# A change to a kernel

A Trainium2 kernel in raw Bass. Each change is traced through the code before it is run; then its result is given, and at the end why.

## The inputs

From the reference program:

~~~python
kernel_name = 'mk_xattn_ffn_d1_seqx_r8_828e6c'
~~~

The reference program's inputs, by name, type and shape:

~~~text
x: float32 [64, 128, 128]
ctx_768: float32 [64, 77, 96]
L0_xattn_q_w: float32 [128, 128]
L0_xattn_q_b: float32 [128]
L0_xattn_kv_w: float32 [96, 256]
L0_xattn_kv_b: float32 [256]
L0_xattn_proj_w: float32 [128, 128]
L0_xattn_proj_b: float32 [128]
L0_ffn_gamma: float32 [128]
L0_ffn_beta: float32 [128]
L0_ffn_router_w: float32 [8, 128]
L0_ffn_W1: float32 [8, 128, 512]
L0_ffn_W2: float32 [8, 512, 128]
~~~

## The kernel

This version passes the check below.

~~~python
from contextlib import ExitStack
import concourse.bass as bass
from concourse import mybir
F = mybir.dt.float32
R = mybir.dt.float32r
U32 = mybir.dt.uint32
ALU = mybir.AluOpType
ACT = mybir.ActivationFunctionType
AX = mybir.AxisListType
NB, S, D = 64, 128, 128
CS, CD = 77, 96
H, HD = 16, 8
E, FF = 8, 512
NC = NB // 4
TC = 4 * S
KC = 4 * CS
SCALE = float(HD) ** -0.5
EPS = 1e-5
TEMP = 1.5
class Queue:
    def __init__(self, sems):
        self.items, self.sems, self.seen = [], sems, {}
    def wait(self, name, value):
        if value > self.seen.get(name, 0):
            self.seen[name] = value
            self.items.append((name, value))
    def do(self, fn, sem=None, n=1):
        self.items.append((fn, sem, n))
        if sem is not None:
            self.sems.count[sem] = self.sems.count.get(sem, 0) + n
    def emit(self, eng):
        for it in self.items:
            if isinstance(it[0], str):
                eng.wait_ge(self.sems[it[0]], it[1])
            else:
                ins = it[0](eng)
                if it[1] is not None:
                    ins.then_inc(self.sems[it[1]], it[2])
class Sems:
    def __init__(self, nc, ctx):
        self.nc, self.ctx, self.count, self.made = nc, ctx, {}, {}
    def __getitem__(self, name):
        if name not in self.made:
            self.made[name] = self.ctx.enter_context(self.nc.semaphore("s_" + name))
        return self.made[name]
class Banks:
    def __init__(self, name, tiles):
        self.name, self.tiles, self.n = name, tiles, 0
    def take(self, q):
        k = self.n
        self.n += 1
        slot, use = k % len(self.tiles), k // len(self.tiles)
        q.wait(f"{self.name}{slot}", use)
        return self.tiles[slot], f"{self.name}{slot}"
class InOrder(Banks):
    def take(self, q):
        k = self.n
        self.n += 1
        q.wait(self.name, k - len(self.tiles) + 1)
        return self.tiles[k % len(self.tiles)], self.name
def xattn_moe(nc, x, ctx_in, qw, qb, kw, kb, vw, vb, pw, pb, gam, bet, rwT, W1, W2, ident, sel, one24, iota, out):
    st = ExitStack()
    with st:
        sems = Sems(nc, st)
        pe, act, dve, pool, sp = (Queue(sems) for _ in range(5))
        def sbt(ctx, name, shape, dt=F):
            return ctx.enter_context(nc.sbuf_tensor(name, shape, dt))
        xres = nc.dram_tensor("xres", (NC, 128, 512), F, kind="Internal").ap()
        wsc = nc.dram_tensor("wsc", (NC, 32, 128), F, kind="Internal").ap()
        xnT = sbt(st, "xnT", [128, NC * TC])
        idf = sbt(st, "idf", [128, 128])
        sa = ExitStack()
        nm_ = [0]
        def A(shape, dt=F, n=1):
            nm_[0] += 1
            ts = [sbt(sa, f"a{nm_[0]}_{i}", shape, dt) for i in range(n)]
            return ts[0] if n == 1 else ts
        selr = A([128, 16, 128], R)
        qwh, qwl, rwh, rwl = (A([128, 128], R) for _ in range(4))
        kwh, kwl = (A([CD, 128], R) for _ in range(2))
        vwf = A([CD, 128])
        pwf = A([128, 128])
        vbb = A([CS, 128])
        pbb = A([128, 128])
        cols = A([128, 8])
        iot = A([128, 4, 8])
        nhalf = A([128, 4])
        xin = A([128, 4, 128], F, 4)
        cin = A([CS, 4, CD], F, 3)
        xh = A([128, 4, 128], F, 2)
        xTh = A([128, TC], R)
        xTl = A([128, TC], R)
        cf = A([CD, KC], F, 2)
        ch, cl = A([CD, KC], R), A([CD, KC], R)
        qf = A([128, TC])
        qh, ql = A([128, TC], R), A([128, TC], R)
        kf = A([128, KC])
        kh, kl = A([128, KC], R), A([128, KC], R)
        qc = A([128, 4, 4, S], R, 2)
        kc = A([128, 4, 4, CS], R, 2)
        qd = A([128, 2, 4, 4, S], R, 2)
        kd = A([128, 2, 4, 4, CS], R, 2)
        v9 = A([CS, 4 * H, 9], F, 2)
        P = A([CS, 4 * S], F, 4)
        mx = A([128, 16], F, 2)
        nm = A([16, 128], R, 2)
        osb = A([128, 4, 128], F, 2)
        rd = A([128, 16], F, 2)
        on = A([128, 128], F, 2)
        oT = A([128, 128], F, 2)
        x1 = A([128, 4, 128], F, 3)
        hh = A([128, 4, 128], F, 2)
        zz = A([128, 4, 128], F, 2)
        xr = A([128, 4, 128], F, 2)
        stg, wst = zz, hh[0]
        bst = A([128, 3, 4, 6])
        mv = A([128, 3, 4, 2], F, 2)
        rs = A([128, 3, 4], F, 2)
        ve = A([128, 3, 4], F, 2)
        zh, zl = A([128, TC], R), A([128, TC], R)
        lg = A([8, TC])
        sm = A([128, 4, 4, 8], F, 2)
        s4 = A([128, 3, 4], F, 2)
        m8 = A([128, 4, 8], F, 2)
        i8 = A([128, 4, 8], U32, 2)
        if8 = A([128, 4, 8], F, 2)
        wd = A([128, 4, 8], F, 2)
        wts = A([32, 128], F, 2)
        pa = ExitStack()
        def pt(ctx, name, n):
            return [ctx.enter_context(nc.psum_tensor(f"{name}{i}", [128, 512], F)) for i in range(n)]
        misc, bS, bT = Banks("misc", pt(pa, "pm", 2)), Banks("bS", pt(pa, "ps", 2)), Banks("bT", pt(pa, "pt", 2))
        bO = Banks("bO", pt(pa, "po", 2))
        def load(dst, src, sem):
            sp.do(lambda e: e.dma_start(dst, src), sem, 16)
        load(idf[:, :], ident, "ld_id")
        for t, (dst, src) in enumerate(((wst[:, 0, :], qw), (wst[0:CD, 1, :], kw), (wst[:, 2, 0:8], rwT), (vwf[:, :], vw),
                                        (pwf[:, :], pw), (vbb[:, :], vb), (pbb[:, :], pb), (cols[:, 0:1], qb),
                                        (cols[:, 1:2], kb), (cols[:, 2:3], gam), (cols[:, 3:4], bet),
                                        (cols[:, 4:5], one24), (iot[:, :, :], iota))):
            load(dst, src, "ld_w")
        n_ldw = sems.count["ld_w"]
        dve.do(lambda e: e.memset(nhalf[:, :], -0.5), "c_nh")
        for i in range(2):
            dve.do(lambda e, i=i: e.memset(v9[i][:, :, :], 1.0), "c_v9")
            dve.do(lambda e, i=i: e.memset(osb[i][:, :, :], 0.0), "c_z")
        for i in range(2):
            pool.do(lambda e, i=i: e.memset(kd[i][:, :, :, :, :].bitcast(F), 0.0), "c_kd")
        for i in range(2):
            pool.do(lambda e, i=i: e.memset(qd[i][:, :, :, :, :].bitcast(F), 0.0), "c_qd")
            dve.do(lambda e, i=i: e.memset(bO.tiles[i][:, :], 0.0), "c_o")
        dve.do(lambda e: e.memset(rwh[:, :].bitcast(F), 0.0), "c_rw")
        dve.do(lambda e: e.memset(rwl[:, :].bitcast(F), 0.0), "c_rw")
        dve.wait("ld_w", n_ldw)
        dve.wait("c_rw", 2)
        dve.do(lambda e: e.tensor_scalar(cols[:, 0:1], cols[:, 0:1], SCALE, None, ALU.mult), "c_qb")
        for hi, src, k in ((qwh[:, :], wst[:, 0, :], "qw"), (kwh[:, :], wst[0:CD, 1, :], "kw"), (rwh[:, 0:8], wst[:, 2, 0:8], "rw")):
            dve.do(lambda e, hi=hi, src=src: e.tensor_copy(hi, src), "c_hi")
        dve.wait("c_hi", 3)
        for hi, lo, src in ((qwh[:, :], qwl[:, :], wst[:, 0, :]), (kwh[:, :], kwl[:, :], wst[0:CD, 1, :]),
                            (rwh[:, 0:8], rwl[:, 0:8], wst[:, 2, 0:8])):
            dve.do(lambda e, hi=hi, lo=lo, src=src: e.tensor_tensor(lo, src, hi.bitcast(F), ALU.subtract), "c_lo")
        for g in range(4):
            if g >= 2:
                sp.wait("c_sel", g - 1)
            load(stg[g % 2][:, :, :], sel[:, 4 * g:4 * g + 4, :], f"ld_sel{g % 2}")
            act.wait(f"ld_sel{g % 2}", 16 * (g // 2 + 1))
            act.do(lambda e, g=g: e.copy(selr[:, 4 * g:4 * g + 4, :], stg[g % 2][:, :, :]), "c_sel")
        done = {}
        def LX(c):
            if c >= 4:
                sp.wait(*done[("x1", 4 * (c - 4) + 3)])
            load(xin[c % 4][:, :, :], x[4 * c:4 * c + 4].rearrange("b n d -> n b d"), f"lx{c % 4}")
            if c >= 3:
                sp.wait("cT", c - 2)
            load(cin[c % 3][:, :, :], ctx_in[4 * c:4 * c + 4].rearrange("b m d -> m b d"), f"lc{c % 3}")
        def norm_stats(c, k, src):
            b = c % 2
            def stats():
                if c >= 1:
                    dve.wait(f"mv{k}", 4 * c)
                for i in range(4):
                    dve.do(lambda e, i=i: e.bn_stats(bst[:, k, i, :], src[:, i, :]), f"bst{k}")
            def aggr():
                dve.wait(f"bst{k}", 4 * c + 4)
                if c >= 2:
                    dve.wait(f"rs{k}", c - 1)
                for i in range(4):
                    dve.do(lambda e, i=i: e.bn_aggr(mv[b][:, k, i, :], bst[:, k, i, :]), f"mv{k}")
                pool.wait("c_nh", 1)
                pool.wait(f"mv{k}", 4 * c + 4)
                pool.do(lambda e: e.tensor_scalar(ve[b][:, k, :], mv[b][:, k, :, 1], EPS, None, ALU.add), f"ve{k}")
                pool.wait(f"ve{k}", c + 1)
                pool.do(lambda e: e.tensor_tensor(rs[b][:, k, :], ve[b][:, k, :], nhalf[:, :], ALU.pow), f"rs{k}")
            return [stats, aggr, None, None, None]
        def norm_apply(c, k, dst, src, sem):
            b = c % 2
            dve.wait(f"rs{k}", c + 1)
            for i in range(4):
                dve.do(lambda e, i=i: e.tensor_scalar(dst[:, i, :], src[:, i, :], mv[b][:, k, i, 0:1], rs[b][:, k, i:i + 1],
                                                      ALU.subtract, ALU.mult), sem)
        def LN1(c):
            steps = norm_stats(c, 0, xin[c % 4])
            return [lambda: dve.wait(f"lx{c % 4}", 16 * (c // 4 + 1)) or steps[0]()] + steps[1:]
        def XH(c):
            if c >= 2:
                dve.wait("xT", c - 1)
            norm_apply(c, 0, xh[c % 2], xin[c % 4], "xh")
        def XP(c):
            pool.wait("ld_w", n_ldw)
            pool.wait("xh", 4 * c + 4)
            for i in range(4):
                pool.do(lambda e, i=i: e.tensor_tensor(xin[c % 4][:, i, :], xin[c % 4][:, i, :], pbb[:, :], ALU.add), "xp")
        def XT(c):
            pe.wait("ld_id", 16)
            pe.wait("xh", 4 * c + 4)
            t, s = misc.take(pe)
            for i in range(4):
                pe.do(lambda e, i=i: e.transpose(t[:, i * 128:(i + 1) * 128], xh[c % 2][:, i, :], idf[:, :]),
                      "xT" if i == 3 else None)
            act.wait("xT", c + 1)
            act.wait("q", c)
            act.do(lambda e: e.copy(xTh[:, :], t[:, :]), "xTh")
            dve.wait("xTh", c + 1)
            dve.do(lambda e: e.tensor_tensor(xTl[:, :], t[:, :], xTh[:, :].bitcast(F), ALU.subtract), s)
            done[("xTl", c)] = (s, sems.count[s])
        def three(pe, out, w, xs, sem):
            (wh, wl), (xh_, xl) = w, xs
            pe.do(lambda e: e.matmul(out, wl, xh_, start=True, stop=False))
            pe.do(lambda e: e.matmul(out, wh, xh_, start=False, stop=False))
            pe.do(lambda e: e.matmul(out, wh, xl, start=False, stop=True), sem)
        def QP(c):
            pe.wait("c_lo", 3)
            pe.wait(*done[("xTl", c)])
            t, s = misc.take(pe)
            three(pe, t[:, :], (qwh[:, :], qwl[:, :]), (xTh[:, :], xTl[:, :]), "q")
            act.wait("c_qb", 1)
            act.wait("q", c + 1)
            act.wait("ql", c)
            act.do(lambda e: e.activation(qf[:, :], t[:, :], ACT.Identity, bias=cols[:, 0:1], scale=SCALE), s)
            done[("qf", c)] = (s, sems.count[s])
        def QH(c):
            dve.wait(*done[("qf", c)])
            dve.wait("qc", 4 * c)
            dve.do(lambda e: e.tensor_copy(qh[:, :], qf[:, :]), "qh")
        def QL(c):
            dve.wait("qh", c + 1)
            dve.do(lambda e: e.tensor_tensor(ql[:, :], qf[:, :], qh[:, :].bitcast(F), ALU.subtract), "ql")
        def CT(c):
            pe.wait(f"lc{c % 3}", 16 * (c // 3 + 1))
            t, s = misc.take(pe)
            for i in range(4):
                pe.do(lambda e, i=i: e.transpose(t[0:CD, i * CS:(i + 1) * CS], cin[c % 3][:, i, :], idf[0:CS, 0:CS]),
                      "cT" if i == 3 else None)
            act.wait("cT", c + 1)
            if c >= 2:
                act.wait("v", c - 1)
            act.do(lambda e: e.copy(cf[c % 2][:, :], t[0:CD, 0:KC]), s)
            done[("cf", c)] = (s, sems.count[s])
        def CH(c):
            dve.wait(*done[("cf", c)])
            dve.wait("k", c)
            dve.do(lambda e: e.tensor_copy(ch[:, :], cf[c % 2][:, :]), "ch")
        def CL(c):
            dve.wait("ch", c + 1)
            dve.do(lambda e: e.tensor_tensor(cl[:, :], cf[c % 2][:, :], ch[:, :].bitcast(F), ALU.subtract), "cl")
        def KP(c):
            pe.wait("cl", c + 1)
            t, s = misc.take(pe)
            three(pe, t[:, 0:KC], (kwh[:, :], kwl[:, :]), (ch[:, :], cl[:, :]), "k")
            act.wait("k", c + 1)
            act.wait("kl", c)
            act.do(lambda e: e.activation(kf[:, :], t[:, 0:KC], ACT.Identity, bias=cols[:, 1:2]), s)
            done[("kf", c)] = (s, sems.count[s])
        def KH(c):
            dve.wait(*done[("kf", c)])
            dve.wait("kc", 4 * c)
            dve.do(lambda e: e.tensor_copy(kh[:, :], kf[:, :]), "kh")
        def KL(c):
            dve.wait("kh", c + 1)
            dve.do(lambda e: e.tensor_tensor(kl[:, :], kf[:, :], kh[:, :].bitcast(F), ALU.subtract), "kl")
        def QC(c, g):
            pe.wait("c_sel", 4)
            pe.wait("ql", c + 1)
            t, s = misc.take(pe)
            pe.do(lambda e: e.matmul(t[:, :], selr[:, g, :], qh[:, :], start=True, stop=False))
            pe.do(lambda e: e.matmul(t[:, :], selr[:, 4 + g, :], ql[:, :], start=False, stop=True), "qc")
            q = act if g % 2 else dve
            q.wait("qc", 4 * c + g + 1)
            if c >= 2:
                q.wait("S", 16 * (c - 1))
                for p in (2 * c - 4, 2 * c - 3):
                    q.wait(f"qd{p % 2}", 64 * (p // 2 + 1))
            v = t[:, :].rearrange("p (i n) -> p i n", i=4)
            if g % 2:
                q.do(lambda e: e.copy(qc[c % 2][:, :, g, :], v), s)
            else:
                q.do(lambda e: e.tensor_copy(qc[c % 2][:, :, g, :], v), s)
            done[("qc", c, g)] = (s, sems.count[s])
        def KCOMB(c, g):
            pe.wait("c_sel", 4)
            pe.wait("kl", c + 1)
            t, s = misc.take(pe)
            pe.do(lambda e: e.matmul(t[:, 0:KC], selr[:, 8 + g, :], kh[:, :], start=True, stop=False))
            pe.do(lambda e: e.matmul(t[:, 0:KC], selr[:, 12 + g, :], kl[:, :], start=False, stop=True), "kc")
            act.wait("kc", 4 * c + g + 1)
            if c >= 2:
                act.wait("T", 16 * (c - 1))
                for p in (2 * c - 4, 2 * c - 3):
                    act.wait(f"kd{p % 2}", 64 * (p // 2 + 1))
            act.do(lambda e: e.activation(kc[c % 2][:, :, g, :], t[:, 0:KC].rearrange("p (i n) -> p i n", i=4), ACT.Identity,
                                          bias=cols[:, 4:5]), s)
            done[("kc", c, g)] = (s, sems.count[s])
        def VP(c):
            pe.wait("ld_w", n_ldw)
            t, s = misc.take(pe)
            for i in range(4):
                pe.do(lambda e, i=i: e.matmul(t[0:CS, i * 128:(i + 1) * 128], cf[c % 2][:, i * CS:(i + 1) * CS], vwf[:, :],
                                              start=True, stop=True), "v" if i == 3 else None)
            dve.wait("v", c + 1)
            dve.wait("c_v9", 2)
            if c >= 2:
                dve.wait("Og", 16 * (c - 1))
            for i in range(4):
                dve.do(lambda e, i=i: e.tensor_tensor(v9[c % 2][:, i * H:(i + 1) * H, 0:8],
                                                      t[0:CS, i * 128:(i + 1) * 128].rearrange("p (h d) -> p h d", h=H),
                                                      vbb[:, :].rearrange("p (h d) -> p h d", h=H), ALU.add),
                       s if i == 3 else "v9")
            done[("v", c)] = (s, sems.count[s])
        def KD(p):
            c, i, s = p // 2, 2 * (p % 2), p % 2
            for g in range(4):
                sp.wait(*done[("kc", c, g)])
            sp.wait("c_kd", 2)
            if p >= 2:
                sp.wait("S", 8 * (p - 1))
            for j in range(4):
                load(kd[s][32 * j:32 * j + 32, :, :, j, :].rearrange("p i g m -> p (i g) m").bitcast(F),
                     kc[c % 2][32 * j:32 * j + 32, i:i + 2, :, :].rearrange("p i g m -> p (i g) m").bitcast(F), f"kd{s}")
        def QD(p):
            c, i, s = p // 2, 2 * (p % 2), p % 2
            for g in range(4):
                sp.wait(*done[("qc", c, g)])
            sp.wait("c_qd", 2)
            if p >= 2:
                sp.wait("T", 8 * (p - 1))
            for j in range(4):
                load(qd[s][32 * j:32 * j + 32, :, :, j, :].rearrange("p i g m -> p (i g) m").bitcast(F),
                     qc[c % 2][32 * j:32 * j + 32, i:i + 2, :, :].rearrange("p i g m -> p (i g) m").bitcast(F), f"qd{s}")
        def SC(b, g):
            c, i, p = b // 4, b % 4, b // 2
            pe.wait(*done[("qc", c, g)])
            pe.wait(f"kd{p % 2}", 64 * (p // 2 + 1))
            t, f = bS.take(pe)
            pe.do(lambda e: e.matmul(t[:, 0:KC], qc[c % 2][:, i, g, :], kd[p % 2][:, b % 2, g, :, :], start=True, stop=True), "S")
            dve.wait("S", 4 * b + g + 1)
            if b >= 2:
                dve.wait("mT", b - 1)
            dve.do(lambda e: e.tensor_reduce(mx[b % 2][:, 4 * g:4 * g + 4], t[:, 0:KC].rearrange("p (j m) -> p j m", j=4),
                                             AX.X, ALU.max, negate=True), f)
            done[("mx", b, g)] = (f, sems.count[f])
        def MT(b):
            p = b // 2
            for g in range(4):
                pe.wait(*done[("mx", b, g)])
            t, f = misc.take(pe)
            pe.do(lambda e: e.transpose(t[0:16, 0:128], mx[b % 2][:, :], idf[:, :]), "mT")
            act.wait("mT", b + 1)
            if b >= 2:
                act.wait(f"nm{b % 2}", 16 * (b // 2))
            act.do(lambda e: e.copy(nm[b % 2][:, :], t[0:16, 0:128]), f)
            sp.wait(f, sems.count[f])
            sp.wait(f"qd{p % 2}", 64 * (p // 2 + 1))
            load(qd[p % 2][24:25, b % 2, :, :, :].rearrange("p g j n -> p (g j) n").bitcast(F), nm[b % 2][:, :].bitcast(F), f"nm{b % 2}")
        def ST(b, g):
            c, i, p, k = b // 4, b % 4, b // 2, 4 * b + g
            pe.wait(f"nm{b % 2}", 16 * (b // 2 + 1))
            t, f = bT.take(pe)
            pe.do(lambda e: e.matmul(t[0:CS, :], kc[c % 2][:, i, g, :], qd[p % 2][:, b % 2, g, :, :], start=True, stop=True), "T")
            act.wait("T", k + 1)
            if k >= 4:
                act.wait("Og", k - 3)
            act.do(lambda e: e.activation(P[k % 4][:, :], t[0:CS, :], ACT.Exp), f)
            done[("p", b, g)] = (f, sems.count[f])
        def PV(b, g):
            c, i, k = b // 4, b % 4, 4 * b + g
            pe.wait(*done[("v", c)])
            pe.wait("c_o", 2)
            pe.wait(*done[("p", b, g)])
            if g == 0:
                PV.t, PV.f = bO.take(pe)
            t, f = PV.t, PV.f
            for j in range(4):
                pe.do(lambda e, j=j: e.matmul(t[32 * j:32 * j + 9, g * 128:(g + 1) * 128], v9[c % 2][:, i * H + 4 * g + j, :],
                                              P[k % 4][:, j * S:(j + 1) * S], start=True, stop=True),
                      "Og" if j == 3 else None)
            if g == 3:
                act.wait("Og", k + 1)
                if b >= 2:
                    act.wait("oX", b - 1)
                act.wait("c_z", 2)
                act.do(lambda e: e.copy(osb[b % 2][:, :, :], t[:, :]), f)
                done[("osb", b)] = (f, sems.count[f])
        def OT(b):
            pe.wait(*done[("osb", b)])
            t, f = misc.take(pe)
            for g in range(4):
                pe.do(lambda e, g=g: e.transpose(t[:, g * 128:(g + 1) * 128], osb[b % 2][:, g, :], idf[:, :]),
                      "oX" if g == 3 else None)
            v = t[:, :].rearrange("p (h r) -> p h r", r=32)
            dve.wait("oX", b + 1)
            if b >= 2:
                dve.wait(done[("on", b - 2)][0], done[("on", b - 2)][1])
            dve.do(lambda e: e.reciprocal(rd[b % 2][:, :], v[:, :, 8]), "rd")
            dve.wait("rd", b + 1)
            if b >= 2:
                dve.wait("onT", b - 1)
            dve.do(lambda e: e.tensor_tensor(on[b % 2][:, :].rearrange("p (h d) -> p h d", d=8), v[:, :, 0:8],
                                             rd[b % 2][:, :].unsqueeze(2).to_broadcast([128, 16, 8]), ALU.mult), f)
            done[("on", b)] = (f, sems.count[f])
        def ONT(b):
            pe.wait(*done[("on", b)])
            t, f = misc.take(pe)
            pe.do(lambda e: e.transpose(t[:, 0:128], on[b % 2][:, :], idf[:, :]), "onT")
            act.wait("onT", b + 1)
            if b >= 2:
                act.wait("pr", b - 1)
            act.do(lambda e: e.copy(oT[b % 2][:, :], t[:, 0:128]), f)
            done[("oT", b)] = (f, sems.count[f])
        def PR(b):
            c, i = b // 4, b % 4
            pe.wait(*done[("oT", b)])
            t, f = misc.take(pe)
            pe.do(lambda e: e.matmul(t[:, 0:128], oT[b % 2][:, :], pwf[:, :], start=True, stop=True), "pr")
            dve.wait("pr", b + 1)
            dve.wait("xp", 4 * c + 4)
            if c >= 3:
                dve.wait("xr", 4 * (c - 2))
            dve.do(lambda e: e.tensor_tensor(x1[c % 3][:, i, :], t[:, 0:128], xin[c % 4][:, i, :], ALU.add), f)
            done[("x1", b)] = (f, sems.count[f])
        def N2(c):
            steps = norm_stats(c, 1, x1[c % 3])
            def first():
                for b in range(4 * c, 4 * c + 4):
                    dve.wait(*done[("x1", b)])
                steps[0]()
            def apply():
                dve.wait("c_lo", 3)
                if c >= 2:
                    dve.wait("xr", 4 * (c - 1))
                norm_apply(c, 1, hh[c % 2], x1[c % 3], "hh")
            return [first] + steps[1:] + [apply]
        def XR(c):
            pool.wait("hh", 4 * c + 4)
            if c >= 2:
                pool.wait(f"sx{c % 2}", 16 * (c // 2))
            for i in range(4):
                pool.do(lambda e, i=i: e.tensor_tensor(xr[c % 2][:, i, :], x1[c % 3][:, i, :], hh[c % 2][:, i, :], ALU.add), "xr")
            sp.wait("xr", 4 * c + 4)
            load(xres[c], xr[c % 2][:, :, :].rearrange("p a b -> p (a b)"), f"sx{c % 2}")
        def N3(c):
            steps = norm_stats(c, 2, hh[c % 2])
            def apply():
                dve.wait("c_sel", 4)
                if c >= 2:
                    dve.wait("zT", c - 1)
                norm_apply(c, 2, zz[c % 2], hh[c % 2], "zz")
            return [lambda: dve.wait("hh", 4 * c + 4) or steps[0]()] + steps[1:] + [apply]
        def ZT(c):
            pe.wait("zz", 4 * c + 4)
            t, f = misc.take(pe)
            for i in range(4):
                pe.do(lambda e, i=i: e.transpose(t[:, i * 128:(i + 1) * 128], zz[c % 2][:, i, :], idf[:, :]),
                      "zT" if i == 3 else None)
            act.wait("zT", c + 1)
            act.do(lambda e: e.activation(xnT[:, c * TC:(c + 1) * TC], t[:, :], ACT.Identity, bias=cols[:, 3:4],
                                          scale=cols[:, 2:3]), f)
            done[("xn", c)] = (f, sems.count[f])
        def ZH(c):
            dve.wait(*done[("xn", c)])
            dve.wait("rt", c)
            dve.do(lambda e: e.tensor_copy(zh[:, :], xnT[:, c * TC:(c + 1) * TC]), "zh")
        def ZL(c):
            dve.wait("zh", c + 1)
            dve.do(lambda e: e.tensor_tensor(zl[:, :], xnT[:, c * TC:(c + 1) * TC], zh[:, :].bitcast(F), ALU.subtract), "zl")
        def RT(c):
            pe.wait("zl", c + 1)
            t, f = misc.take(pe)
            three(pe, t[:, :], (rwh[:, :], rwl[:, :]), (zh[:, :], zl[:, :]), "rt")
            act.wait("rt", c + 1)
            act.wait("lT", c)
            act.do(lambda e: e.copy(lg[:, :], t[0:8, :]), f)
            done[("lg", c)] = (f, sems.count[f])
        def LT(c):
            b = c % 2
            pe.wait(*done[("lg", c)])
            t, f = misc.take(pe)
            for i in range(4):
                pe.do(lambda e, i=i: e.transpose(t[:, i * 8:(i + 1) * 8], lg[:, i * 128:(i + 1) * 128], idf[0:8, 0:8]),
                      "lT" if i == 3 else None)
            v = t[:, 0:32].rearrange("p (i e) -> p i e", e=8)
            dve.wait("lT", c + 1)
            dve.do(lambda e: e.tensor_reduce(s4[b][:, 0, :], v, AX.X, ALU.max), "r1")
            done[("lgt", c)] = (v, f)
        def LS(c):
            b = c % 2
            v, f = done[("lgt", c)]
            dve.wait("r1", c + 1)
            dve.do(lambda e: e.tensor_tensor(sm[b][:, 0, :, :], v, s4[b][:, 0, :].unsqueeze(2).to_broadcast([128, 4, 8]),
                                             ALU.subtract), f)
            act.wait(f, sems.count[f])
            act.do(lambda e: e.activation(sm[b][:, 1, :, :], sm[b][:, 0, :, :], ACT.Exp, scale=1.0 / TEMP), "r2")
        def TOP(c):
            b = c % 2
            s_, r_ = sm[b], s4[b]
            def total():
                dve.wait("r2", c + 1)
                dve.do(lambda e: e.tensor_reduce(r_[:, 1, :], s_[:, 1, :, :], AX.X, ALU.add), "r3")
            def inverse():
                dve.wait("r3", c + 1)
                dve.do(lambda e: e.reciprocal(r_[:, 2, :], r_[:, 1, :]), "r4")
            def probs():
                dve.wait("r4", c + 1)
                dve.do(lambda e: e.tensor_tensor(s_[:, 2, :, :], s_[:, 1, :, :],
                                                 r_[:, 2, :].unsqueeze(2).to_broadcast([128, 4, 8]), ALU.mult), "r5")
            def sort():
                dve.wait("r5", c + 1)
                for i in range(4):
                    dve.do(lambda e, i=i: e.max(m8[b][:, i, :], s_[:, 2, i, :]), "r6")
            def index():
                dve.wait("r6", 4 * c + 4)
                for i in range(4):
                    dve.do(lambda e, i=i: e.max_index(i8[b][:, i, :], m8[b][:, i, :], s_[:, 2, i, :]), "r7")
            def floats():
                dve.wait("r7", 4 * c + 4)
                dve.do(lambda e: e.tensor_copy(if8[b][:, :, :], i8[b][:, :, :]), "r8")
            def equal():
                dve.wait("r8", c + 1)
                for k in range(2):
                    dve.do(lambda e, k=k: e.tensor_tensor(s_[:, 3 * k, :, :], iot[:, :, :],
                                                          if8[b][:, :, k].unsqueeze(2).to_broadcast([128, 4, 8]),
                                                          ALU.is_equal), "r9")
            def either():
                dve.wait("r9", 2 * c + 2)
                dve.do(lambda e: e.tensor_tensor(s_[:, 0, :, :], s_[:, 0, :, :], s_[:, 3, :, :], ALU.add), "r10")
            def weights():
                dve.wait("r10", c + 1)
                if c >= 2:
                    dve.wait("wT", c - 1)
                dve.do(lambda e: e.tensor_tensor(wd[b][:, :, :], s_[:, 0, :, :], s_[:, 2, :, :], ALU.mult), "wd")
            return [total, inverse, probs, sort, index, floats, equal, either, weights]
        def WT(c):
            b = c % 2
            pe.wait("wd", c + 1)
            t, f = misc.take(pe)
            pe.do(lambda e: e.transpose(t[0:32, 0:128], wd[b][:, :, :].rearrange("p a b -> p (a b)"), idf[:, :]), "wT")
            act.wait("wT", c + 1)
            if c >= 2:
                act.wait(f"sw{b}", 16 * (c // 2))
            act.do(lambda e: e.copy(wts[b][:, :], t[0:32, 0:128]), f)
            sp.wait(f, sems.count[f])
            load(wsc[c], wts[b][:, :], f"sw{b}")
        def at(c, *fns):
            return [lambda fn=fn: fn(c) for fn in fns] if 0 <= c < NC else []
        def front(c0, i):
            c, n = c0 + 1, c0 + 2
            if i == 0:
                return at(c, XH, CT, XT, CH, XP, CL)
            if i == 1:
                return at(c, KP, QP) + at(n, LX) + at(c, KH, KL, QH, QL)
            two = lambda *gs: [(lambda g=g: KCOMB(c, g)) if k == "k" else (lambda g=g: QC(c, g)) for k, g in gs] if 0 <= c < NC else []
            if i == 2:
                return two(("k", 0), ("k", 1), ("k", 2), ("k", 3), ("q", 0), ("q", 1))
            return two(("q", 2), ("q", 3)) + at(c, VP) + (LN1(n) if 0 <= n < NC else [])
        tail = []
        ok = lambda b: 0 <= b < NB
        for t in range(-8, NB + 14):
            c0, i = divmod(t, 4)
            if i == 0 and 0 <= c0 - 2 < NC:
                c = c0 - 2
                tail += N2(c) + N3(c) + at(c, XR, ZT) + [None] + at(c, ZH, ZL, RT) + [None] + at(c, LT, LS) + [None] + TOP(c) + at(c, WT)
            near = front(c0, i)
            steps = []
            if t % 2 == 1 and ok(t + 1):
                KD((t + 1) // 2)
            if t % 2 == 0 and ok(t):
                steps.append(lambda: QD(t // 2))
            u, v = t - 2, t - 3
            for g in range(4):
                if ok(t):
                    steps.append(lambda g=g: SC(t, g))
                if ok(u):
                    steps.append(lambda g=g: ST(u, g))
                if g < 2 and ok(v):
                    steps.append(lambda g=g: PV(v, g + 2))
                if g >= 2 and ok(u):
                    steps.append(lambda g=g: PV(u, g - 2))
                if g == 2 and ok(v):
                    steps.append(lambda: OT(v))
            if ok(v):
                steps.append(lambda: ONT(v))
            if ok(t):
                steps.append(lambda: MT(t))
            if ok(v):
                steps.append(lambda: PR(v))
            n = max(len(steps), 1)
            fed = 0
            for k in range(n):
                if k < len(steps):
                    steps[k]()
                while near and fed < len(near) * (k + 1) // n:
                    f_ = near[fed]
                    fed += 1
                    if f_:
                        f_()
                if tail and (i or k > n // 2):
                    f_ = tail.pop(0)
                    if f_:
                        f_()
            for f_ in near[fed:]:
                if f_:
                    f_()
        for f_ in tail:
            if f_:
                f_()
        endA = {k: v for k, v in sems.count.items() if v}
        sa.close()
        pa.close()
        sb_, pb_ = ExitStack(), ExitStack()
        nb = [0]
        def Bt(shape, dt=F, n=1):
            nb[0] += 1
            ts = [sbt(sb_, f"b{nb[0]}_{i}", shape, dt) for i in range(n)]
            return ts[0] if n == 1 else ts
        w1h, w1l, w2h, w2l = (Bt([128, E, 512], R) for _ in range(4))
        wraw = Bt([128, 2, 512], F, 2)
        gh, gl = Bt([128, TC], R, 2), Bt([128, TC], R, 2)
        sf, sh, sl = Bt([128, TC], F, 3), Bt([128, TC], R, 6), Bt([128, TC], R, 6)
        wb = Bt([128, TC], F, 4)
        ty = Bt([128, TC], F, 2)
        acc = Bt([128, TC], F, 2)
        xo = Bt([128, TC], F, 2)
        oo = Bt([128, TC], F, 2)
        bH, bY, bF = Banks("bH", pt(pb_, "qh", 4)), InOrder("yw", pt(pb_, "qy", 2)), InOrder("oo", pt(pb_, "qf", 1))
        for q in (pe, act, dve, sp):
            for k, v in endA.items():
                q.wait(k, v)
        W2v = W2.rearrange("e (k p) d -> e p k d", p=128)
        def WL(e_):
            s = e_ % 2
            if e_ >= 2:
                sp.wait("wlo", 2 * (e_ - 1))
            load(wraw[s][:, 0, :], W1[e_], f"wr{s}")
            load(wraw[s][:, 1, :].rearrange("p (k d) -> p k d", k=4), W2v[e_], f"wr{s}")
        def WS(e_):
            s = e_ % 2
            dve.wait(f"wr{s}", 32 * (e_ // 2 + 1))
            for hi, k in ((w1h, 0), (w2h, 1)):
                dve.do(lambda e, hi=hi, k=k: e.tensor_copy(hi[:, e_, :], wraw[s][:, k, :]), "whi")
            dve.wait("whi", 2 * e_ + 2)
            for hi, lo, k in ((w1h, w1l, 0), (w2h, w2l, 1)):
                dve.do(lambda e, hi=hi, lo=lo, k=k: e.tensor_tensor(lo[:, e_, :], wraw[s][:, k, :], hi[:, e_, :].bitcast(F),
                                                                  ALU.subtract), "wlo")
        def GP(c):
            s = c % 2
            if c >= 2:
                dve.wait("M1", 32 * (c - 1))
            dve.do(lambda e: e.tensor_copy(gh[s][:, :], xnT[:, c * TC:(c + 1) * TC]), "gh")
            dve.wait("gh", c + 1)
            dve.do(lambda e: e.tensor_tensor(gl[s][:, :], xnT[:, c * TC:(c + 1) * TC], gh[s][:, :].bitcast(F), ALU.subtract), "gl")
        def WB(u):
            c, e_, s = u // E, u % E, u % 4
            if u >= 4:
                sp.wait("yw", u - 3)
            src = wsc[c].rearrange("(t e) n -> e t n", t=4)[e_].partition_broadcast(128)
            load(wb[s][:, :].rearrange("p (t n) -> p t n", t=4), src, f"wb{s}")
        def M1(u, f):
            c, e_, k = u // E, u % E, 4 * u + f
            pe.wait("wlo", 2 * min(u + 1, E))
            pe.wait("gl", c + 1)
            t, s = bH.take(pe)
            fs = slice(f * 128, (f + 1) * 128)
            three(pe, t[:, :], (w1h[:, e_, fs], w1l[:, e_, fs]), (gh[c % 2][:, :], gl[c % 2][:, :]), "M1")
            act.wait("M1", k + 1)
            if k >= 3:
                act.wait("sl", k - 2)
            act.do(lambda e: e.activation(sf[k % 3][:, :], t[:, :], ACT.Silu), "sf")
            if k >= 6:
                act.wait("M2", k - 5)
            act.do(lambda e: e.activation(sh[k % 6][:, :], t[:, :], ACT.Silu), s)
            dve.wait("sf", k + 1)
            dve.wait(s, sems.count[s])
            if k >= 6:
                dve.wait("M2", k - 5)
            dve.do(lambda e: e.tensor_tensor(sl[k % 6][:, :], sf[k % 3][:, :], sh[k % 6][:, :].bitcast(F), ALU.subtract), "sl")
        def M2(u, f):
            c, e_, k = u // E, u % E, 4 * u + f
            pe.wait("sl", k + 1)
            if f == 0:
                M2.t, _ = bY.take(pe)
            t = M2.t
            fs = slice(f * 128, (f + 1) * 128)
            pe.do(lambda e: e.matmul(t[:, :], w2l[:, e_, fs], sh[k % 6][:, :], start=(f == 0), stop=False))
            pe.do(lambda e: e.matmul(t[:, :], w2h[:, e_, fs], sh[k % 6][:, :], start=False, stop=False))
            pe.do(lambda e: e.matmul(t[:, :], w2h[:, e_, fs], sl[k % 6][:, :], start=False, stop=(f == 3)), "M2")
        def YW(u):
            c, e_, s = u // E, u % E, u % 4
            t = M2.t
            dve.wait("M2", 4 * u + 4)
            dve.wait(f"wb{s}", 16 * (u // 4 + 1))
            if e_ == 0:
                if c >= 2:
                    dve.wait("fT", c - 1)
                dve.do(lambda e: e.tensor_tensor(acc[c % 2][:, :], t[:, :], wb[s][:, :], ALU.mult), "yw")
            else:
                dve.do(lambda e: e.tensor_tensor(ty[u % 2][:, :], t[:, :], wb[s][:, :], ALU.mult), "yw")
            dve.wait("yw", u + 1)
            if e_:
                if e_ > 1:
                    dve.wait("ac", c * 7 + e_ - 1)
                dve.do(lambda e: e.tensor_tensor(acc[c % 2][:, :], acc[c % 2][:, :], ty[u % 2][:, :], ALU.add), "ac")
        def XO(c):
            s = c % 2
            if c >= 2:
                sp.wait("oo", c - 1)
            load(xo[s][:, :], xres[c], f"xo{s}")
        def FIN(c):
            s = c % 2
            pe.wait("ac", 7 * c + 7)
            t, f = bF.take(pe)
            for i in range(4):
                pe.do(lambda e, i=i: e.transpose(t[:, i * 128:(i + 1) * 128], acc[s][:, i * 128:(i + 1) * 128], idf[:, :]),
                      "fT" if i == 3 else None)
            dve.wait("fT", c + 1)
            dve.wait(f"xo{s}", 16 * (c // 2 + 1))
            if c >= 2:
                dve.wait(f"so{s}", 16 * (c // 2))
            dve.do(lambda e: e.tensor_tensor(oo[s][:, :], t[:, :], xo[s][:, :], ALU.add), "oo")
            sp.wait("oo", c + 1)
            load(out[4 * c:4 * c + 4].rearrange("b n d -> n b d"), oo[s][:, :].rearrange("p (b d) -> p b d", b=4), f"so{s}")
        WL(0)
        WL(1)
        WB(0)
        WB(1)
        GP(0)
        NU = NC * E
        LAG = 3
        for k in range(4 * NU + LAG + 1):
            u, f = divmod(k, 4)
            c, e_ = divmod(u, E)
            if u < NU:
                if f == 0:
                    if u < E:
                        WS(u)
                        if u + 2 < E:
                            WL(u + 2)
                    if u + 2 < NU:
                        WB(u + 2)
                    if e_ == 4:
                        XO(c)
                        if c + 1 < NC:
                            GP(c + 1)
                M1(u, f)
            k2 = k - LAG
            if 0 <= k2 < 4 * NU:
                u2, f2 = divmod(k2, 4)
                M2(u2, f2)
                if f2 == 3:
                    YW(u2)
            if k >= 4 * E and (k - 4 * E) % (4 * E) == 6:
                FIN((k - 4 * E) // (4 * E))
        FIN(NC - 1)
        for s in range(2):
            sp.wait(f"so{s}", 16 * (NC // 2))
            sp.wait(f"sx{s}", 16 * (NC // 2))
            sp.wait(f"sw{s}", 16 * (NC // 2))
        block = st.enter_context(nc.Block())
        @block.sync
        def _(e):
            sp.emit(e)
        @block.tensor
        def _(e):
            pe.emit(e)
        @block.scalar
        def _(e):
            act.emit(e)
        @block.vector
        def _(e):
            dve.emit(e)
        @block.gpsimd
        def _(e):
            pool.emit(e)
        pb_.close()
        sb_.close()
def _selectors():
    import numpy as np
    sel = np.zeros((128, 16, 128), np.float32)
    for kind, parts in enumerate(((0, 2), (1,), (0, 1), (2,))):
        for g in range(4):
            for j in range(4):
                for d in range(HD):
                    for p in parts:
                        sel[(4 * g + j) * HD + d, 4 * kind + g, 32 * j + 8 * p + d] = 1.0
    return sel
def kernel(**inputs):
    import numpy as np
    import concourse.bacc as bacc
    from concourse.bass_utils import run_bass_kernel_spmd
    i = {k: np.asarray(v) for k, v in inputs.items()}
    col = lambda a: a.reshape(128, 1)
    rows = lambda a, n: np.broadcast_to(a.reshape(1, 128), (n, 128))
    one24 = np.zeros((128, 1), np.float32)
    one24[24] = 1.0
    iota = np.broadcast_to(np.arange(8, dtype=np.float32), (128, 4, 8))
    args = [
        ("x", i["x"]), ("ctx", i["ctx_768"]), ("qw", i["L0_xattn_q_w"]), ("qb", col(i["L0_xattn_q_b"])),
        ("kw", i["L0_xattn_kv_w"][:, 0:128]), ("kb", col(i["L0_xattn_kv_b"][0:128])),
        ("vw", i["L0_xattn_kv_w"][:, 128:256]), ("vb", rows(i["L0_xattn_kv_b"][128:256], CS)),
        ("pw", i["L0_xattn_proj_w"]), ("pb", rows(i["L0_xattn_proj_b"], 128)),
        ("gam", col(i["L0_ffn_gamma"])), ("bet", col(i["L0_ffn_beta"])), ("rwT", i["L0_ffn_router_w"].T),
        ("W1", i["L0_ffn_W1"]), ("W2", i["L0_ffn_W2"]), ("ident", np.eye(128, dtype=np.float32)),
        ("sel", _selectors()), ("one24", one24), ("iota", iota),
    ]
    nc = bacc.Bacc("TRN2", target_bir_lowering=False, num_devices=1)
    arrays, aps = {}, []
    for name, a in args:
        a = np.ascontiguousarray(a)
        arrays[f"in_{name}"] = a
        aps.append(nc.dram_tensor(f"in_{name}", a.shape, mybir.dt.from_np(a.dtype), kind="ExternalInput").ap())
    o = nc.dram_tensor("out_0", (NB, S, D), F, kind="ExternalOutput").ap()
    xattn_moe(nc, *aps, o)
    r = run_bass_kernel_spmd(nc, [arrays], core_ids=[0])
    return r.results[0]["out_0"]
~~~

## The check

Each version is built for the chip and then run in the instruction-level simulator with its race detector on. The run must end, and the outputs must be finite and agree with the reference within bounds. A version can fail by a data race, a semaphore race, a deadlock, NaN or inf, wrong values, a read of memory that it has not written, or a refusal by the build. The simulator fills memory that was never written with NaN and refuses most reads of bytes that still belong to an earlier tile.

## Change 1, to the kernel above

~~~diff
--- before.py
+++ after.py
@@ -565,20 +565,22 @@
         def front(c0, i):
             c, n = c0 + 1, c0 + 2
             if i == 0:
-                return at(c, XH, CT, XT, CH, XP, CL)
+                return at(c, CT, XH, CH, CL, XT, XP)
             if i == 1:
-                return at(c, KP, QP) + at(n, LX) + at(c, KH, KL, QH, QL)
+                return at(c, KP, QP, KH) + at(n, LX) + at(c, KL, QH, QL) + [None]
             two = lambda *gs: [(lambda g=g: KCOMB(c, g)) if k == "k" else (lambda g=g: QC(c, g)) for k, g in gs] if 0 <= c < NC else []
             if i == 2:
                 return two(("k", 0), ("k", 1), ("k", 2), ("k", 3), ("q", 0), ("q", 1))
             return two(("q", 2), ("q", 3)) + at(c, VP) + (LN1(n) if 0 <= n < NC else [])
+        def after(c):
+            return (N2(c) + N3(c) + at(c, XR) + [None] * 2 + at(c, ZT) + [None] * 2 + at(c, ZH, ZL) + [None] * 2 + at(c, RT)
+                    + [None] * 3 + [lambda: LT(c) or LS(c)] + [None] * 2 + TOP(c) + [None] * 2 + at(c, WT))
         tail = []
         ok = lambda b: 0 <= b < NB
-        for t in range(-8, NB + 14):
+        for t in range(-8, NB + 15):
             c0, i = divmod(t, 4)
-            if i == 0 and 0 <= c0 - 2 < NC:
-                c = c0 - 2
-                tail += N2(c) + N3(c) + at(c, XR, ZT) + [None] + at(c, ZH, ZL, RT) + [None] + at(c, LT, LS) + [None] + TOP(c) + at(c, WT)
+            if i == 1 and 0 <= c0 - 2 < NC:
+                tail += after(c0 - 2)
             near = front(c0, i)
             steps = []
             if t % 2 == 1 and ok(t + 1):
@@ -595,14 +597,14 @@
                     steps.append(lambda g=g: PV(v, g + 2))
                 if g >= 2 and ok(u):
                     steps.append(lambda g=g: PV(u, g - 2))
+                if g == 0 and ok(t - 1):
+                    steps.append(lambda: MT(t - 1))
+                if g == 1 and ok(t - 4):
+                    steps.append(lambda: PR(t - 4))
                 if g == 2 and ok(v):
                     steps.append(lambda: OT(v))
             if ok(v):
                 steps.append(lambda: ONT(v))
-            if ok(t):
-                steps.append(lambda: MT(t))
-            if ok(v):
-                steps.append(lambda: PR(v))
             n = max(len(steps), 1)
             fed = 0
             for k in range(n):
@@ -613,7 +615,7 @@
                     fed += 1
                     if f_:
                         f_()
-                if tail and (i or k > n // 2):
+                if tail:
                     f_ = tail.pop(0)
                     if f_:
                         f_()
~~~

### Trace

**Step 1. The hunks.**
- `front`, i==0: order becomes CT, XH, CH, CL, XT, XP. Touches `misc` banks, cf, ch, cl, xh, xTh, xTl, xin.
- `front`, i==1: KH moves ahead of LX, and a trailing `None` is added. Touches kf, kh, kl, qh, ql, xin, cin.
- `after(c)`: the tail gains gaps, and LT and LS become one entry. Touches, among others, xr, xnT, zh, zl, lg, sm, s4 and the misc banks.
- The loop runs to `NB + 15`, and the tail is appended at i==1 instead of i==0.
- MT(t) at the end of t becomes MT(t-1) after group 0 of t. Touches mx, nm, qd row 24, SP order.
- PR(t-3) at the end of t becomes PR(t-4) in group 1. Touches oT, x1, xin.
- The tail pops at every step.

**Step 2. What a reorder can break.** No engine instruction is new; only queue order differs. Two questions follow. Does each wait name a count already traced, so that trace order is a valid global order without a cycle? Does each reuse keep its explicit wait? A `done[...]` key read too early would also stop the build.

**Step 3. i==0.** CH reads `done[("cf", c)]`, set by CT two entries earlier. CL waits `ch` c+1, just traced. XT waits `xh` 4c+4, traced by XH. XP waits the same count.
- CT overwrites cf[c%2] after `act.wait("v", c - 1)`. VP(c-2) follows KP(c-2) on PE, and KP waited `cl`, so CH and CL of c-2 have read cf by then.
- ch and cl: CH waits `k` c, meaning KP(c-1) has finished, and CL follows it.
- xTh: ACT waits `q` c; xTl is written after `xTh` c+1, so it is behind that as well.
- Does CT now overtake XT's `pe.wait("ld_id", 16)`? In the old list CT also stood before XT, and XH puts nothing on PE. CT(0) is PE's first instruction in both versions, with the same `lc0` wait, behind the same SP loads. The diff creates no new access here; how the detector orders `idf` against `lc0` is not altered by it.

**Step 4. i==1.** KH needs `done[("kf", c)]` from KP, which is first. KL waits `kh` c+1. QH needs qf from QP, and QP needs `done[("xTl", c)]` from i==0. LX(n) with n=c0+2, at t=4n-7, waits `done[("x1", 4(n-4)+3)]`; that is PR(4n-13), now at t=4n-9, two iterations earlier. For n=4: t=9, PR(3) at t=7. The key exists. `cT` n-2 covers CT(n-3), long traced. The `None` is skipped by `if f_`, also when `near` is just `[None]`.

**Step 5. MT delayed.** At t, MT(t-1) reads `done[("mx", t-1, g)]`, all four traced in t-1.
- mx reuse: SC(t,0) comes before MT(t-1) and waits `dve.wait("mT", b - 1)` = t-1. That counts MT(0..t-2), the last traced in t-1. For t=2: value 1, MT(0) traced at t=1. The buffer mx[t%2] belonged to t-2, so this is exactly the needed release.
- ST(t-2,0) waits `nm` for b=t-2; its load was traced in t-1. For t=2: ST(0,0), nm0 at 16, MT(0) at t=1.
- Last trip: t=64, `ok(63)`, MT(63); ST(63) is at t=65.

**Step 6. SP order around MT.** At even t, QD(t/2) now precedes MT(t-1)'s load on SP. Can QD wait on something behind that load? It waits `T` 8*(p-1) = 4(t-2), so STs up to b=t-3, traced by t-1 and fed by nm(t-3), whose load was traced at t-2. No cycle. At odd t, KD((t+1)/2) waits `S` 4(t-1), SCs up to b=t-2, all traced; those depend on mT of t-4 or older.
- MT's load waits `qd{p%2}` for p=(t-1)//2: t=4 gives p=1, with QD(1) traced at t=2; t=5 gives p=2, QD(2) at t=4. The next QD into the same slot waits for the STs that used the row, so row 24 has one writer at a time.
- nm[b%2]: ACT waits `nm{b%2}` 16*(b//2) before refilling, so loads sharing that semaphore do not overlap. The Trainium skill's DMA page warns that two in-flight DMAs sharing a semaphore can satisfy a wait early; that wait excludes it.

**Step 7. PR delayed.** ONT(b) at t=b+3 waits `pr` b-1, PR(0..b-2); PR(b-2) is at t=b+2. `oT[b%2]` is held until then. PR(b) at b+4 reads `done[("oT", b)]` from b+3.
- x1[c%3]: PR(4c) at t=4c+4 waits `xr` 4(c-2), which needs XR(c-3). Its tail is appended at t=4(c-1)+1=4c-3, and XR is item 13 of an iteration with at least 16 steps. For c=3: PR(12) at t=16, XR(0) at t=9. Traced in time.
- PR(63) is at t=67, inside the range ending at 78.

**Step 8. Tail against x1 and itself.** after(c) is appended at t=4c+9. PR(4c+3) is at t=4c+7, so `first()` finds every key. Length: 6+6+1+2+1+2+2+2+1+3+1+2+9+2+1=41, against about 66 steps in four iterations, so no backlog in the middle. At the end, after(14) starts at t=65 and receives 11+5+1+1=18 pops before after(15) is appended at t=69; FIFO keeps the order, and the last `for f_ in tail` empties it. Thus `lT`, `rt`, `zT`, `xr` waits for c-1 or c-2 always follow their increments.

**Step 9. LT with LS.** LT ends in an assignment, so `LT(c) or LS(c)` runs LS. `c` is the parameter of `after`, so no late binding. LT takes a misc bank whose release is traced in LS; joining them keeps other takes from being traced between. LS still waits `r1` for its same-engine read, as the Trainium skill's Vector page requires, since DRAIN does not make such a read safe.
- sm[b][:,1] is rewritten by Exp only after LS(c)'s increment, behind probs(c-2) and weights on DVE. wd waits `wT` c-1.

**Step 10. Banks.** Each `take` waits for the slot's previous release, now traced by then in every case: misc users release in the same function, or in the joined LT/LS. bO: PV(v,3) is at g==1, before PV(u,0) at g==2, so `PV.t` is not replaced early, and OT(v) still follows. Increments from ACT and DVE on one misc slot are chained through PE's wait, so no wait is met by an unordered one.

**Step 11. Statistics buffers and phase B.** mv and rs slots are rewritten two chunks later behind `rs` c-1 and DVE's wait on `bst{k}` 4c+4, which counts DVE instructions that come after the reads of chunk c-2; POOL waits `mv` first. hh waits `xr` 4(c-1), zz waits `zT` c-1. `endA` is taken after the tail is drained, so phase B waits for every moved instruction.

**Step 12. Weighing.** No wait names a future increment, no key is read early, and each reuse keeps a guard. The riskiest change is SC(t,0) writing mx[t%2] before MT(t-1) is traced; `dve.wait("mT", b - 1)` closes it, because only MT(t-2) must be complete. The version is expected to pass.

Verdict before the run: it passes the check (chance of passing: 94 in 100).

### Result

The version passed the check.

## Why change 1 passed

A near version deadlocked:

~~~text
DeadlockException: Deadlock detected!
simulate(): machine quiescent with 31 timeline(s) still parked — deadlock:
  core 0 I-14454: parked on SemWait { wait: SyncWait { sync_type: semaphore, id: 165, ant_name: Some("s_oX"), wait_mode: sem_ge_imm, wait_value: Some(8), wait_reg: None }, receive_overhead_ns: 11 }
  core 0 I-1785: parked on SemWait { wait: SyncWait { sync_type: semaphore, id: 110, ant_name: Some("s_misc1"), wait_mode: sem_ge_imm, wait_value: Some(40), wait_reg: None }, receive_overhead_ns: 29 }
[cut]
~~~

From that version to this one:

~~~diff
--- before.py
+++ after.py
@@ -573,4 +573,7 @@
                 return two(("k", 0), ("k", 1), ("k", 2), ("k", 3), ("q", 0), ("q", 1))
             return two(("q", 2), ("q", 3)) + at(c, VP) + (LN1(n) if 0 <= n < NC else [])
+        def after(c):
+            return (N2(c) + N3(c) + at(c, XR) + [None] * 2 + at(c, ZT) + [None] * 2 + at(c, ZH, ZL) + [None] * 2 + at(c, RT)
+                    + [None] * 3 + [lambda: LT(c) or LS(c)] + [None] * 2 + TOP(c) + [None] * 2 + at(c, WT))
         tail = []
         ok = lambda b: 0 <= b < NB
@@ -578,7 +581,5 @@
             c0, i = divmod(t, 4)
             if i == 1 and 0 <= c0 - 2 < NC:
-                c = c0 - 2
-                tail += (N2(c) + N3(c) + at(c, XR) + [None] * 2 + at(c, ZT) + [None] * 2 + at(c, ZH, ZL) + [None] * 2 + at(c, RT)
-                         + [None] * 3 + at(c, LT) + [None] + at(c, LS) + [None] * 2 + TOP(c) + [None] * 2 + at(c, WT))
+                tail += after(c0 - 2)
             near = front(c0, i)
             steps = []
~~~

The easiest place to break is the misc bank that `LT` takes and `LS` releases. `misc` has two tiles, and each take waits on PE for the slot's previous release. `[lambda: LT(c) or LS(c)]` queues LS's DVE release before any later take is traced.

In the near version the entries were `at(c, LT) + [None] + at(c, LS)`. The tail appended at t=9 gets 16 pops there, so LT(0), item 27, is popped at step 11 of t=10, and LS(0) at step 13. At step 12 `near` feeds a KCOMB, which takes the other slot. At step 13 `OT(7)` runs before the pop and takes LT's slot.

PE then parks at that take. OT(7)'s `dve.wait("oX", b + 1)`, value 8, stands on DVE ahead of LS, which holds the release. The message shows these two waits: `s_oX` at 8 and `s_misc1` at 40. The message does not name the take, but the count does: 81 misc takes are traced before OT(7)'s, so it falls on `misc1` and waits for 40.

The deciding rule is from the code: a slot's release must be queued before another take of that slot, if the releasing engine would wait on that taker's work ahead of the release. The kernel above kept LT and LS as adjacent entries with no `None`, under other pop timing.

The trace in hindsight. Steps 9 and 10 decided it: "joining them keeps other takes from being traced between" is exactly what the near version lacked. They did not trace which takes would fall between; those are a KCOMB and OT(7). Step 12 named mx as the riskiest place, while the near run broke at the misc bank. Recounting gives the same 41 tail entries, 18 pops from t=65 to t=68, `qd` slots and x1 waits. Step 3's doubt about `idf` is settled for this checker only: no race was reported. The Trainium skill's DMA page says that completion is not FIFO per issuing engine, and the chip side is not run.

To carry over. When a schedule splits a bank's take from its release into separate queue entries, count the takes that can be traced between them against the number of banks, and check whether the releasing engine waits on one of those takers first.
